# Transformer block: layer norm, latent causal attention and tanh feed-forward

A Trainium2 kernel in raw Bass, and a series of changes to it. Each change is traced through the code, then its result is given.

The kernel takes NB batches through a software pipeline. Each engine runs a prelude, then steps (k, s) with four steps to a batch, with the middle batches inside `Fori`, and then a tail. In one step pe forms scores for one head group and dve finds their row maxima, while for earlier groups pool negates the maxima in three bf16 parts, act takes the exponentials and pe forms the outputs. The spare slots listed in `FILLS` share the one PSUM bank `sh_ps` for projections, transposes and the feed-forward layer. sp loads `xin` and `xres`, stacks the bf16 parts and stores `xo` by DMA. Order between engines comes from counting semaphores, most of whose targets are computed from the batch and step numbers.

## The inputs

The reference program's inputs, by name, type and shape:

~~~text
L0_attn_x: float32 [32, 512, 256]
L0_attn_W_dq: float32 [64, 256]
L0_attn_W_uq: float32 [256, 64]
L0_attn_W_dkv: float32 [64, 256]
L0_attn_W_uk: float32 [256, 64]
L0_attn_W_uv: float32 [256, 64]
L0_attn_W_o: float32 [256, 256]
L0_ffn_weight: float32 [256, 256]
L0_ffn_aux_weight1: float32 [256, 256]
L0_ffn_aux_weight2: float32 [256, 256]
L0_ffn_bias: float32 [256]
~~~

## The kernel

This version passes the check below.

~~~python
from contextlib import ExitStack
import concourse.bass as bass
from concourse import mybir
F32 = mybir.dt.float32
BF16 = mybir.dt.bfloat16
ALU = mybir.AluOpType
ACT = mybir.ActivationFunctionType
P = 128
NH, HS = 16, 16
HQ = 4
NQ = NH // HQ
PARTS = 6
ROWS = PARTS * HS
Q_PART = (0, 0, 1, 1, 0, 2)
K_PART = (0, 1, 0, 1, 2, 0)
PAIRS = 5
UNITS = 10
EPS = 1e-5
MASKED = -3.0e38
FILLS = (
    (0, 0, "A xT0"), (0, 1, "A xT1"), (0, 2, "M 0"), (0, 3, "A down"), (0, 4, "A qk0"),
    (1, 0, "A qk1"), (1, 1, "A qk2"), (1, 2, "A qk3"), (1, 2, "M 1"), (1, 3, "D y0"), (1, 4, "D y1"),
    (2, 0, "D y2"), (2, 1, "D y3"), (2, 2, "M 2"), (2, 3, "A v0"), (2, 4, "A v1"),
    (3, 1, "D xT0"), (3, 2, "D xT1"), (3, 2, "M 3"), (3, 3, "D f0"), (3, 4, "D f1"),
)
Y_SLOTS = [f[:2] for f in FILLS if f[2][:3] == "D y"]
A_FILLS = [f[2] for f in FILLS if f[2][0] == "A"]
D_FILLS = [f[2] for f in FILLS if f[2][0] == "D"]
def block_kernel(nc, x, w_down, w_uq, w_uqT, w_uk, w_dq, w_uv, w_oT, w_1T, w_a1, w_a2, bias, out):
    NB, T, C = x.shape
    NT = T // P
    CT = C // P
    L = w_uk.shape[1]
    SCALE = float(HS) ** -0.5
    assert (NT, CT, L) == (4, 2, 64)
    def known(k):
        return isinstance(k, int)
    def fills(k):
        return [f[2] for f in FILLS if not (f[2][0] == "A" and known(k) and k == NB - 1)
                and not (f[2][0] == "D" and known(k) and k == 0)]
    def fill_no(k, name):
        if known(k) and k == -1:
            return A_FILLS.index(name)
        base = len(A_FILLS)
        if known(k) and k == 0:
            return base + fills(0).index(name)
        base += len(fills(0))
        if known(k) and k == NB:
            return base + len(FILLS) * (NB - 2) + len(fills(NB - 1)) + D_FILLS.index(name)
        return (k - 1) * len(FILLS) + base + fills(k).index(name)
    def wait(eng, sem, value):
        if not known(value) or value > 0:
            eng.wait_ge(sem, value)
    def wait_apart(eng, sem, value, constant):
        eng.wait_ge(sem, value)
        if not known(value):
            eng.wait_ge(constant, 1)
    with ExitStack() as ctx:
        def sb(name, shape, dt=F32):
            return ctx.enter_context(nc.sbuf_tensor(name, shape, dt))
        def pb(name, shape, dt=F32):
            return ctx.enter_context(nc.psum_tensor(name, shape, dt))
        def sem(name):
            return ctx.enter_context(nc.semaphore(name))
        wd = sb("wd", [P, CT, P])
        wuq = sb("wuq", [P, CT, L])
        wuk = sb("wuk", [P, CT, L])
        wdq = sb("wdq", [L, C])
        wuv = sb("wuv", [P, CT, L])
        woT = sb("woT", [P, CT, C])
        w1T = sb("w1T", [P, CT, C])
        wa1 = sb("wa1", [P, CT, C])
        wa2 = sb("wa2", [P, CT, C])
        gqk = sb("gqk", [L, L])
        m1T = sb("m1T", [P, CT, C])
        wf = sb("wf", [P, CT, C])
        wq = sb("wq", [P, C])
        wk = sb("wk", [P, C])
        wv = sb("wv", [P, C])
        bias_b = sb("bias_b", [P, 2, C])
        ident = sb("ident", [P, P])
        ident_b = sb("ident_b", [P, P], BF16)
        causal = sb("causal", [P, T])
        after = sb("after", [P, 2, P], BF16)
        half = sb("half", [P, NT])
        xin = sb("xin", [P, NT, C])
        xres = sb("xres", [P, NT, C])
        stats = sb("stats", [P, NT, 6])
        mv = sb("mv", [P, NT, 2])
        ve = sb("ve", [P, NT])
        rstd = sb("rstd", [P, NT])
        shift = sb("shift", [P, NT])
        nshift = sb("nshift", [P, NT])
        xn = sb("xn", [P, NT, C])
        xnT = sb("xnT", [P, CT, T])
        downT = sb("downT", [P, T])
        part = [[sb(f"{n}part{i}", [P, 2, T], BF16) for i in range(3)] for n in "qk"]
        rest = [[sb(f"{n}rest{g}", [P, T]) for g in range(2)] for n in "qk"]
        qs = [sb(f"qs{i}", [P, NH, T], BF16) for i in range(2)]
        ks = [sb(f"ks{i}", [P, NH, T], BF16) for i in range(2)]
        vv = [sb(f"vv{i}", [P, NT, NH, 32]) for i in range(2)]
        mx = sb("mx", [P, NQ, NT, HQ])
        scrap = sb("scrap", [P, 2, T])
        nm = sb("nm", [P, 2, NT, 3, HQ], BF16)
        nr = sb("nr", [P, 2, 2, NT, HQ])
        nmT = sb("nmT", [3 * HQ, 2, T], BF16)
        probs = [sb(f"probs{u}", [P, 2, T]) for u in range(PAIRS)]
        yT = sb("yT", [P, NQ, T])
        rden = sb("rden", [P, 2, NH])
        yb = sb("yb", [P, NT, C])
        x1 = sb("x1", [P, NT, C])
        stats2 = sb("stats2", [P, NT, 6])
        mv2 = sb("mv2", [P, NT, 2])
        ve2 = sb("ve2", [P, NT])
        rstd2 = sb("rstd2", [P, NT])
        shift2 = sb("shift2", [P, NT])
        nshift2 = sb("nshift2", [P, NT])
        xn2 = sb("xn2", [P, NT, C])
        xn2T = sb("xn2T", [P, CT, T])
        hb = sb("hb", [P, 2, 2, C])
        th = sb("th", [P, 2, 2, C])
        xo = sb("xo", [P, 2, 2, C])
        st_ps = pb("st_ps", [P, 2, 2, T])
        s_ps = pb("s_ps", [P, 2, T])
        pv_ps = pb("pv_ps", [P, T])
        sh_ps = pb("sh_ps", [P, T])
        sh_bf = sh_ps[:].bitcast(BF16)
        w_in = sem("w_in")
        consts = sem("consts")
        tri0 = sem("tri0")
        prep_mm = sem("prep_mm")
        prep_out = sem("prep_out")
        x_in = sem("x_in")
        r_in = sem("r_in")
        stat1, mv1 = sem("stat1"), sem("mv1")
        pool1 = sem("pool1")
        xn_ok = sem("xn_ok")
        filled = sem("filled")
        emptied = sem("emptied")
        hi_ok = sem("hi_ok")
        mid_ok = sem("mid_ok")
        low_ok = sem("low_ok")
        stacked = sem("stacked")
        s_full = sem("s_full")
        s_read = sem("s_read")
        neg = sem("neg")
        max_in = [sem(f"max_in{i}") for i in range(2)]
        st_full = sem("st_full")
        exp_ok = sem("exp_ok")
        pv_ok = sem("pv_ok")
        yT_ok = sem("yT_ok")
        rden_ok = sem("rden_ok")
        x1_ok = sem("x1_ok")
        stat2, mv2_ok = sem("stat2"), sem("mv2_ok")
        pool2 = sem("pool2")
        xn2_ok = sem("xn2_ok")
        th_ok = sem("th_ok")
        xo_ok = sem("xo_ok")
        xo_out = [sem(f"xo_out{i}") for i in range(2)]
        N_W = 12
        block = ctx.enter_context(nc.Block())
        def programme(eng, prelude, step, tail):
            prelude()
            step(-1, 3, 1)
            for s in range(4):
                step(0, s, 0)
            with eng.Fori(0, (NB - 4) // 2) as i:
                for odd in range(2):
                    for s in range(4):
                        step(i * 2 + 1 + odd, s, 1 - odd)
            for k in range(NB - 3, NB):
                for s in range(4):
                    step(k, s, k % 2)
            step(NB, 0, 0)
            tail()
        def has(k, s):
            if not known(k):
                return True, True, True
            n = 4 * k + s
            return 0 <= n - 1 < NQ * NB, 0 <= n < NQ * NB, 0 <= n + 1 < NQ * NB
        def has_pv(k, s):
            return not known(k) or 0 <= 4 * k + s - 2 < NQ * NB
        def has_batch(b):
            return not known(b) or 0 <= b < NB
        def jobs(k):
            if not known(k):
                return True, True
            return 0 <= k < NB - 1, 1 <= k < NB
        def step_fills(k, s, u):
            if known(k) and k in (-1, NB):
                return []
            return [f[2] for f in FILLS if f[:2] == (s, u) and f[2] in fills(k)]
        @block.sync
        def _(sp):
            def load_x(b):
                wait(sp, xn_ok, b)
                sp.dma_start(xin[:], x[b].rearrange("(t p) c -> p t c", p=P)).then_inc(x_in, 16)
            def load_res(b):
                sp.dma_start(xres[:], x[b].rearrange("(t p) c -> p t c", p=P)).then_inc(r_in, 16)
            def stack_parts(b, par, which):
                stack, order = ((qs, Q_PART), (ks, K_PART))[which]
                if which == 0:
                    wait(sp, st_full, (b - 1) * (PAIRS * NQ))
                for r, p in sorted(enumerate(order), key=lambda a: a[1]):
                    sp.wait_ge((hi_ok, mid_ok, low_ok)[p], b * 4 + 2 * (which + 1))
                    sp.dma_start(stack[par][HS * r:HS * (r + 1), :, :], part[which][p][:])\
                        .then_inc(stacked, 16)
            def max_rows(k, s, par):
                sp.wait_ge(emptied, fill_no(k, f"M {s}") + 1)
                sp.dma_start(qs[par][ROWS:ROWS + 3, HQ * s:HQ * (s + 1), :], nmT[:, s % 2, :])\
                    .then_inc(max_in[s % 2], 16)
            def store(b, f):
                sp.wait_ge(xo_ok, b * 2 + (f + 1))
                sp.dma_start(out[b, 2 * f * P:2 * (f + 1) * P, :].rearrange("(t p) c -> p t c", p=P),
                             xo[:, f]).then_inc(xo_out[f], 16)
            def prelude():
                load_x(0)
                for dst, src in ((wd, w_down), (wuq, w_uq), (wuk, w_uk), (wuv, w_uv), (woT, w_oT),
                                 (w1T, w_1T), (wa1, w_a1), (wa2, w_a2)):
                    sp.dma_start(dst[:], src.rearrange("(t p) n -> p t n", p=P)).then_inc(w_in, 16)
                sp.dma_start(wdq[:], w_dq).then_inc(w_in, 16)
                for t in range(2):
                    sp.dma_start(bias_b[:, t, :], bias.partition_broadcast(P)).then_inc(w_in, 16)
                sp.wait_ge(consts, 1)
                sp.dma_start(wq[0:L, :], w_uqT).then_inc(w_in, 16)
                load_x(1)
                stack_parts(0, 0, 0)
                stack_parts(0, 0, 1)
            def step(k, s, par):
                _, mt, _ = has(k, s)
                a, d = jobs(k)
                if s == 0 and mt:
                    if has_batch(k + 2):
                        load_x(k + 2)
                    if d:
                        load_res(k - 1)
                if s == 1 and a:
                    stack_parts(k + 1, 1 - par, 0)
                if mt:
                    max_rows(k, s, par)
                if s == 1 and a:
                    stack_parts(k + 1, 1 - par, 1)
                if s == 3 and d:
                    store(k - 1, 0)
                    store(k - 1, 1)
            def tail():
                load_res(NB - 1)
                store(NB - 1, 0)
                store(NB - 1, 1)
                for f in range(2):
                    sp.wait_ge(xo_out[f], 16 * NB)
            programme(sp, prelude, step, tail)
        @block.gpsimd
        def _(pool):
            def prelude():
                for t in (wk, wv, wq, ident, ident_b, causal, after):
                    nc.gpsimd.memset(t[:], 0.0)
                for i in range(2):
                    for t in (qs[i], ks[i], vv[i]):
                        nc.gpsimd.memset(t[:], 0.0)
                nc.gpsimd.memset(half[:], -0.5).then_inc(tri0, 1)
                pool.wait_ge(tri0, 1)
                for i in range(2):
                    nc.gpsimd.memset(ks[i][ROWS:ROWS + 3, :, :], 1.0).then_inc(tri0, 1)
                    pool.wait_ge(tri0, i + 2)
                for i in range(2):
                    nc.gpsimd.memset(vv[i][:, :, :, HS:HS + 1], 1.0)
                for t in (ident, ident_b):
                    nc.gpsimd.affine_select(out=t[:], in_=t[:], compare_op=ALU.not_equal, fill=1.0, base=0,
                                            pattern=[[-1, P]], channel_multiplier=1)
                nc.gpsimd.affine_select(out=after[:], in_=after[:], compare_op=ALU.is_ge, fill=MASKED, base=0,
                                        pattern=[[0, 2], [1, P]], channel_multiplier=-1)
                tri = causal[:, T - P:T]
                nc.gpsimd.affine_select(out=tri, in_=tri, compare_op=ALU.is_ge, fill=MASKED, base=0,
                                        pattern=[[-1, P]], channel_multiplier=1).then_inc(consts, 1)
                norm1(0)
                for j in range(4):
                    low(0, j)
            def norm(b, src, into, mean_var, done, chain, ok, tmp):
                ve_, rstd_, shift_, nshift_ = tmp
                wait_apart(pool, done, b + 1, consts)
                nc.gpsimd.tensor_scalar(ve_[:], mean_var[:, :, 1], 1.0, EPS, ALU.mult, ALU.add)\
                    .then_inc(chain, 1)
                pool.wait_ge(chain, b * 4 + 1)
                nc.gpsimd.tensor_tensor(rstd_[:], ve_[:], half[:], ALU.pow).then_inc(chain, 1)
                pool.wait_ge(chain, b * 4 + 2)
                nc.gpsimd.tensor_tensor(shift_[:], mean_var[:, :, 0], rstd_[:], ALU.mult).then_inc(chain, 1)
                wait_apart(pool, chain, b * 4 + 3, consts)
                nc.gpsimd.tensor_scalar(nshift_[:], shift_[:], -1.0, 1.0, ALU.mult, ALU.mult)\
                    .then_inc(chain, 1)
                wait_apart(pool, chain, b * 4 + 4, consts)
                for t in range(NT):
                    last = nc.gpsimd.tensor_scalar(into[:, t, :], src[:, t, :], rstd_[:, t:t + 1],
                                                   nshift_[:, t:t + 1], ALU.mult, ALU.add)
                last.then_inc(ok, 1)
            def norm1(b):
                norm(b, xin, xn, mv, mv1, pool1, xn_ok, (ve, rstd, shift, nshift))
            def norm2(b):
                norm(b, x1, xn2, mv2, mv2_ok, pool2, xn2_ok, (ve2, rstd2, shift2, nshift2))
            def low(b, j):
                which, g = j // 2, j % 2
                pool.wait_ge(mid_ok, b * 4 + (j + 1))
                nc.gpsimd.tensor_tensor(part[which][2][:, g, :], rest[which][g][:], part[which][1][:, g, :],
                                        ALU.subtract).then_inc(low_ok, 1)
            def negate(n, s):
                i = s % 2
                m = mx[:, s, :, :]
                wait_apart(pool, s_read, n * UNITS + UNITS, consts)
                nc.gpsimd.tensor_scalar(nm[:, i, :, 0, :], m, -1.0, 1.0, ALU.mult, ALU.mult).then_inc(neg, 1)
                pool.wait_ge(neg, n * 5 + 1)
                nc.gpsimd.tensor_tensor(nr[:, i, 0], m, nm[:, i, :, 0, :], ALU.add).then_inc(neg, 1)
                wait_apart(pool, neg, n * 5 + 2, consts)
                nc.gpsimd.tensor_scalar(nm[:, i, :, 1, :], nr[:, i, 0], -1.0, 1.0, ALU.mult, ALU.mult)\
                    .then_inc(neg, 1)
                pool.wait_ge(neg, n * 5 + 3)
                nc.gpsimd.tensor_tensor(nr[:, i, 1], nr[:, i, 0], nm[:, i, :, 1, :], ALU.add).then_inc(neg, 1)
                wait_apart(pool, neg, n * 5 + 4, consts)
                nc.gpsimd.tensor_scalar(nm[:, i, :, 2, :], nr[:, i, 1], -1.0, 1.0, ALU.mult, ALU.mult)\
                    .then_inc(neg, 1)
            def add_residual(k, t):
                b = k - 1
                pool.wait_ge(emptied, fill_no(k, f"D y{t}") + 1)
                if t == 0:
                    pool.wait_ge(r_in, b * 16 + 16)
                nc.gpsimd.tensor_tensor(x1[:, t, :], yb[:, t, :], xres[:, t, :], ALU.add)\
                    .then_inc(x1_ok, 1)
            def add_ffn(b, f):
                pool.wait_ge(th_ok, b * 2 + (f + 1))
                wait(pool, xo_out[f], b * 16)
                nc.gpsimd.tensor_tensor(xo[:, f], x1[:, 2 * f:2 * f + 2, :], th[:, f], ALU.add)\
                    .then_inc(xo_ok, 1)
            def step(k, s, par):
                st, mt, _ = has(k, s)
                a, d = jobs(k)
                n = k * 4 + s
                for u in range(PAIRS):
                    if u == 0 and mt:
                        negate(n, s)
                    if a and s == 1 and u < 4:
                        low(k + 1, u)
                    if d and (s, u) in Y_SLOTS:
                        add_residual(k, Y_SLOTS.index((s, u)))
                    if d and (s, u) == (2, 4):
                        norm2(k - 1)
                    if (s, u) == (3, 3) and has_batch(k + 2):
                        norm1(k + 2)
                    if d and (s, u) == (3, 4):
                        add_ffn(k - 1, 0)
                        add_ffn(k - 1, 1)
            def tail():
                for t in range(NT):
                    add_residual(NB, t)
                norm2(NB - 1)
                add_ffn(NB - 1, 0)
                add_ffn(NB - 1, 1)
            programme(pool, prelude, step, tail)
        @block.scalar
        def _(act):
            def copy_out(k, name, dst, src):
                act.wait_ge(filled, fill_no(k, name) + 1)
                nc.scalar.activation(dst, src, ACT.Copy).then_inc(emptied, 1)
            def hi(k, j):
                which, g = j // 2, j % 2
                act.wait_ge(filled, fill_no(k, f"A qk{j}") + 1)
                if j == 0:
                    wait(act, stacked, (k + 1) * (16 * 2 * PARTS))
                nc.scalar.activation(part[which][0][:, g, :], sh_ps[:], ACT.Copy).then_inc(hi_ok, 1)
            def mid(k, j):
                which, g = j // 2, j % 2
                act.wait_ge(emptied, fill_no(k, f"A qk{j}") + 1)
                nc.scalar.activation(part[which][1][:, g, :], rest[which][g][:], ACT.Copy).then_inc(mid_ok, 1)
            def values(k, f, par):
                copy_out(k, f"A v{f}", vv[par][:, 2 * f:2 * f + 2, :, 0:HS],
                         sh_ps[:].rearrange("p (t h d) -> p t h d", t=2, h=NH))
            def prelude():
                copy_out(-1, "A xT0", xnT[:, 0, :], sh_ps[:])
                copy_out(-1, "A xT1", xnT[:, 1, :], sh_ps[:])
                copy_out(-1, "A down", downT[:], sh_ps[:])
                for j in range(4):
                    hi(-1, j)
                    mid(-1, j)
                act.wait_ge(consts, 1)
                values(-1, 0, 0)
                values(-1, 1, 0)
            def exp(n, s, u):
                pair = (n - 1) * PAIRS + u
                act.wait_ge(st_full, pair + 1)
                wait(act, pv_ok, (n - 2) * 3 + (1, 1, 2, 2, 3)[u])
                nc.scalar.activation(probs[u][:], st_ps[:, (s + 1 + u) % 2, :, :], ACT.Exp, scale=SCALE)\
                    .then_inc(exp_ok, 1)
            def outputs(k, s, n):
                act.wait_ge(pv_ok, (n - 2) * 3 + 3)
                if s == 2 and jobs(k)[1]:
                    act.wait_ge(filled, fill_no(k, "D y3") + 1)
                nc.scalar.activation(yT[:, (s - 2) % NQ, :], pv_ps[:], ACT.Copy).then_inc(yT_ok, 1)
            def tanh(k, f):
                act.wait_ge(emptied, fill_no(k, f"D f{f}") + 1)
                nc.scalar.activation(th[:, f], hb[:, f], ACT.Tanh).then_inc(th_ok, 1)
            def step(k, s, par):
                st, mt, _ = has(k, s)
                a, d = jobs(k)
                n = k * 4 + s
                for u in range(PAIRS):
                    if st:
                        exp(n, s, u)
                    if u == 2 and has_pv(k, s):
                        outputs(k, s, n)
                    if u == 2 and a and s == 1:
                        mid(k, 2)
                        hi(k, 3)
                    if u == 2 and d and s == 3:
                        copy_out(k, "D xT1", xn2T[:, 1, :], sh_ps[:])
                    if u == 2 and mt:
                        act.wait_ge(filled, fill_no(k, f"M {s}") + 1)
                        nc.scalar.activation(nmT[:, s % 2, :], sh_bf[0:3 * HQ, 0:T], ACT.Copy)\
                            .then_inc(emptied, 1)
                    if a and (s, u) == (0, 0):
                        copy_out(k, "A xT0", xnT[:, 0, :], sh_ps[:])
                    if a and (s, u) == (0, 1):
                        copy_out(k, "A xT1", xnT[:, 1, :], sh_ps[:])
                    if a and (s, u) == (0, 3):
                        copy_out(k, "A down", downT[:], sh_ps[:])
                    if a and (s, u) == (0, 4):
                        hi(k, 0)
                    if a and s == 1 and u < 2:
                        mid(k, u)
                        hi(k, u + 1)
                    if a and (s, u) == (1, 3):
                        mid(k, 3)
                    if a and s == 2 and u >= 3:
                        values(k, u - 3, 1 - par)
                    if d and (s, u) == (3, 1):
                        copy_out(k, "D xT0", xn2T[:, 0, :], sh_ps[:])
                    if d and (s, u) == (3, 4):
                        tanh(k, 0)
                        tanh(k, 1)
            def tail():
                outputs(NB, 1, 4 * NB + 1)
                copy_out(NB, "D xT0", xn2T[:, 0, :], sh_ps[:])
                copy_out(NB, "D xT1", xn2T[:, 1, :], sh_ps[:])
                tanh(NB, 0)
                tanh(NB, 1)
            programme(act, prelude, step, tail)
        @block.vector
        def _(dve):
            def prep(i, dst, src):
                dve.wait_ge(prep_mm, i + 1)
                nc.vector.tensor_copy(dst, src).then_inc(prep_out, 1)
            def statistics(src, tiles, st_, done):
                for t in tiles:
                    last = nc.vector.bn_stats(st_[:, t, :], src[:, t, :])
                if tiles[-1] == NT - 1:
                    last.then_inc(done, 1)
            def aggregate(b, st_, done, mean_var, ok):
                wait_apart(dve, done, b + 1, consts)
                for t in range(NT):
                    last = nc.vector.bn_aggr(mean_var[:, t, :], st_[:, t, :])
                last.then_inc(ok, 1)
            def stats1(b):
                dve.wait_ge(x_in, b * 16 + 16)
                wait(dve, xn_ok, b)
                statistics(xin, range(NT), stats, stat1)
            def left(k, j):
                which, g = j // 2, j % 2
                dve.wait_ge(hi_ok, k * 4 + (4 + j + 1))
                nc.vector.tensor_tensor(rest[which][g][:], sh_ps[:], part[which][0][:, g, :], ALU.subtract)\
                    .then_inc(emptied, 1)
            def unit(n, s, i):
                wait_apart(dve, s_full, n * UNITS + (i + 1), consts)
                for hh, t, at in unit_parts(i):
                    last = nc.vector.tensor_tensor_reduce(
                        scrap[:, i % 2, at:at + P * (t + 1)], s_ps[:, i % 2, at:at + P * (t + 1)],
                        causal[:, T - P * (t + 1):T], 1.0, MASKED, ALU.add, ALU.max,
                        mx[:, s, t, hh:hh + 1])
                last.then_inc(s_read, 1)
            def normalise(k, t):
                b = k - 1
                y = sh_ps[:].rearrange("p (h e) -> p h e", h=NH)
                dve.wait_ge(filled, fill_no(k, f"D y{t}") + 1)
                nc.vector.reciprocal(rden[:, t % 2, :], y[:, :, HS]).then_inc(rden_ok, 1)
                dve.wait_ge(rden_ok, b * NT + (t + 1))
                nc.vector.tensor_tensor(yb[:, t, :].rearrange("p (h d) -> p h d", h=NH), y[:, :, 0:HS],
                                        rden[:, t % 2, :].unsqueeze(2).to_broadcast([P, NH, HS]), ALU.mult)\
                    .then_inc(emptied, 1)
            def stats2_(b, tiles):
                dve.wait_ge(x1_ok, b * NT + (tiles[-1] + 1))
                statistics(x1, tiles, stats2, stat2)
            def add_bias(k, f):
                dve.wait_ge(filled, fill_no(k, f"D f{f}") + 1)
                nc.vector.tensor_tensor(hb[:, f], sh_ps[:].rearrange("p (t c) -> p t c", t=2), bias_b[:],
                                        ALU.add).then_inc(emptied, 1)
            def prelude():
                dve.wait_ge(consts, 1)
                prep(0, gqk[:], st_ps[0:L, 0, 0, 0:L])
                prep(1, wk[L:P, :], st_ps[L:P, 0, 1, 0:C])
                prep(2, wv[L:P, :], st_ps[L:P, 1, 0, 0:C])
                prep(3, m1T[:], st_ps[:, 1, 1, :].rearrange("p (t c) -> p t c", t=CT))
                prep(4, wf[:], s_ps[:, 0, :].rearrange("p (t c) -> p t c", t=CT))
                stats1(0)
                aggregate(0, stats, stat1, mv, mv1)
                for j in range(4):
                    left(-1, j)
            def step(k, s, par):
                _, _, ss = has(k, s)
                a, d = jobs(k)
                for u in range(PAIRS):
                    if ss:
                        for i in (2 * u, 2 * u + 1):
                            unit(k * 4 + (s + 1), (s + 1) % NQ, i)
                    if a and (s, u) == (0, 4):
                        left(k, 0)
                    if a and s == 1 and u < 3:
                        left(k, u + 1)
                    if d and (s, u) in Y_SLOTS:
                        normalise(k, Y_SLOTS.index((s, u)))
                    if d and (s, u) == (2, 2):
                        stats2_(k - 1, [0, 1])
                    if d and (s, u) == (2, 3):
                        stats2_(k - 1, [2, 3])
                        aggregate(k - 1, stats2, stat2, mv2, mv2_ok)
                    if (s, u) == (3, 1) and has_batch(k + 2):
                        stats1(k + 2)
                    if (s, u) == (3, 2) and has_batch(k + 2):
                        aggregate(k + 2, stats, stat1, mv, mv1)
                    if d and s == 3 and u >= 3:
                        add_bias(k, u - 3)
            def tail():
                for t in range(NT):
                    normalise(NB, t)
                stats2_(NB - 1, range(NT))
                aggregate(NB - 1, stats2, stat2, mv2, mv2_ok)
                add_bias(NB, 0)
                add_bias(NB, 1)
            programme(dve, prelude, step, tail)
        @block.tensor
        def _(pe):
            mm = nc.tensor.matmul
            def prelude():
                pe.wait_ge(w_in, 16 * N_W)
                pe.wait_ge(consts, 1)
                for c in range(CT):
                    last = mm(st_ps[0:L, 0, 0, 0:L], wuq[:, c, :], wuk[:, c, :], start=c == 0, stop=c == CT - 1)
                last.then_inc(prep_mm, 1)
                pe.wait_ge(prep_out, 1)
                mm(st_ps[L:P, 0, 1, 0:C], gqk[:], wdq[:], start=True, stop=True).then_inc(prep_mm, 1)
                for c in range(CT):
                    last = mm(st_ps[L:P, 1, 0, 0:C], wuv[:, c, :], woT[:, c, :], start=c == 0, stop=c == CT - 1)
                last.then_inc(prep_mm, 1)
                for m in range(CT):
                    for c in range(CT):
                        last = mm(st_ps[:, 1, 1, C * m:C * (m + 1)], wa1[:, c, P * m:P * (m + 1)], w1T[:, c, :],
                                  start=c == 0, stop=c == CT - 1)
                last.then_inc(prep_mm, 1)
                pe.wait_ge(prep_out, 4)
                for m in range(CT):
                    for c in range(CT):
                        last = mm(s_ps[:, 0, C * m:C * (m + 1)], m1T[:, c, P * m:P * (m + 1)], wa2[:, c, :],
                                  start=c == 0, stop=c == CT - 1)
                last.then_inc(prep_mm, 1)
                pe.wait_ge(prep_out, 5)
                for name in A_FILLS:
                    fill(-1, name, 0)
            def fill(k, name, s):
                wait(pe, emptied, fill_no(k, name))
                kind, i = name[:-1], int(name[-1]) if name[-1].isdigit() else 0
                if name[:3] == "A x":
                    if i == 0:
                        pe.wait_ge(xn_ok, k + 2)
                    for t in range(NT):
                        last = nc.tensor.transpose(sh_ps[:, P * t:P * (t + 1)], xn[:, t, P * i:P * (i + 1)],
                                                   ident[:])
                elif name == "A down":
                    for c in range(CT):
                        last = mm(sh_ps[:], wd[:, c, :], xnT[:, c, :], start=c == 0, stop=c == CT - 1)
                elif name[:3] == "A q":
                    w, g = (wq, wk)[i // 2], i % 2
                    last = mm(sh_ps[:], w[:, P * g:P * (g + 1)], downT[:], start=True, stop=True)
                elif name[:3] == "A v":
                    for t in range(2):
                        at = P * (2 * i + t)
                        last = mm(sh_ps[:, C * t:C * (t + 1)], downT[:, at:at + P], wv[:], start=True, stop=True)
                elif name[:1] == "M":
                    pe.wait_ge(neg, (k * 4 + s) * 5 + 5)
                    for t in range(NT):
                        last = nc.tensor.transpose(sh_bf[0:3 * HQ, P * t:P * (t + 1)],
                                                   nm[:, s % 2, t, :, :].rearrange("p i h -> p (i h)"), ident_b[:])
                elif name[:3] == "D y":
                    pe.wait_ge(yT_ok, k * 4)
                    for q in range(NQ):
                        last = nc.tensor.transpose(sh_ps[:, P * q:P * (q + 1)], yT[:, q, P * i:P * (i + 1)],
                                                   ident[:])
                elif name[:3] == "D x":
                    if i == 0:
                        pe.wait_ge(xn2_ok, k)
                    for t in range(NT):
                        last = nc.tensor.transpose(sh_ps[:, P * t:P * (t + 1)], xn2[:, t, P * i:P * (i + 1)],
                                                   ident[:])
                else:
                    for t in range(2):
                        at = P * (2 * i + t)
                        for c in range(CT):
                            last = mm(sh_ps[:, C * t:C * (t + 1)], xn2T[:, c, at:at + P], wf[:, c, :],
                                      start=c == 0, stop=c == CT - 1)
                last.then_inc(filled, 1)
            def transposed_scores(k, s, u, par):
                q, sp_, pair = (s - 1) % NQ, (1 - par if s == 0 else par), (k * 4 + (s - 1)) * PAIRS + u
                if u == 0:
                    pe.wait_ge(max_in[(s - 1) % 2], k * 32 + (16 * (s // 2 + 1) if s % 2 else 16 * (s // 2)))
                wait(pe, exp_ok, pair - 1)
                for bank in range(2):
                    to = st_ps[:, (s + 1 + u) % 2, bank, :]
                    at_diagonal, masks = {0: (to[:, 0:P], 1), 1: (to[:, 0:2 * P], 2), 2: (
                        to.rearrange("p (x y) -> p x y", x=2)[:, :, 0:P], 2)}[u // 2]
                    mm(at_diagonal, ident_b[:], after[:, 0:masks, :], start=True, stop=False,
                       skip_group_check=True)
                    for b_, at, hh, j in pair_parts(u):
                        if b_ == bank:
                            h = HQ * q + hh
                            last = mm(to[:, at:at + T - P * j], ks[sp_][:, h, P * j:P * (j + 1)],
                                      qs[sp_][:, h, P * j:T], start=False, stop=True, skip_group_check=True)
                last.then_inc(st_full, 1)
            def scores(k, s, i, par):
                q, sp_, n = (s + 1) % NQ, (1 - par if s == NQ - 1 else par), k * 4 + (s + 1)
                if q == 0 and i == 0:
                    pe.wait_ge(stacked, (k + 2) * (16 * 2 * PARTS))
                wait(pe, s_read, n * UNITS + (i - 1))
                for hh, t, at in unit_parts(i):
                    h = HQ * q + hh
                    last = mm(s_ps[:, i % 2, at:at + P * (t + 1)], qs[sp_][0:ROWS, h, P * t:P * (t + 1)],
                              ks[sp_][0:ROWS, h, 0:P * (t + 1)], start=True, stop=True)
                last.then_inc(s_full, 1)
            def outputs(k, s, lag, tiles, par):
                q, vp, n = (s - lag) % NQ, (1 - par if s < lag else par), k * 4 + (s - lag)
                u = {0: 1, 1: 3, 2: 4}[tiles[0]]
                pe.wait_ge(exp_ok, n * PAIRS + (u + 1))
                if tiles[0] == 0:
                    wait(pe, yT_ok, n)
                for j in tiles:
                    for hh in range(HQ):
                        u, bank, at = next((u, b_, a_) for u in range(PAIRS) for b_, a_, h_, j_ in pair_parts(u)
                                           if (h_, j_) == (hh, j))
                        last = mm(pv_ps[32 * hh:32 * (hh + 1), P * j:T], vv[vp][:, j, HQ * q + hh, :],
                                  probs[u][:, bank, at:at + T - P * j], start=j == 0, stop=j == 2,
                                  skip_group_check=True)
                last.then_inc(pv_ok, 1)
            def step(k, s, par):
                st, _, ss = has(k, s)
                for u in range(PAIRS):
                    if st:
                        transposed_scores(k, s, u, par)
                    if ss:
                        scores(k, s, 2 * u, par)
                    if u == 0 and has_pv(k, s):
                        outputs(k, s, 2, [1, 3], par)
                    if u == 1 and has_pv(k, s):
                        outputs(k, s, 2, [2], par)
                    if u == 3 and st:
                        outputs(k, s, 1, [0], par)
                    if ss:
                        scores(k, s, 2 * u + 1, par)
                    for name in step_fills(k, s, u):
                        fill(k, name, s)
            def tail():
                outputs(NB, 1, 2, [1, 3], 0)
                outputs(NB, 1, 2, [2], 0)
                for name in D_FILLS:
                    fill(NB, name, 0)
            programme(pe, prelude, step, tail)
def pair_parts(u):
    if u < 2:
        return [(b, 0, 2 * u + b, 0) for b in range(2)]
    if u < 4:
        return [(b, at, 2 * (u - 2) + b, j) for b in range(2) for at, j in ((0, 3), (P, 1))]
    return [(b, 2 * P * i, 2 * b + i, 2) for b in range(2) for i in range(2)]
def unit_parts(i):
    a, i = 2 * (i // 5), i % 5
    if i < 2:
        return [(a + i, 3, 0)]
    if i < 4:
        return [(a + i - 2, 2, 0), (a + i - 2, 0, 3 * P)]
    return [(a, 1, 0), (a + 1, 1, 2 * P)]
def kernel(L0_attn_x, L0_attn_W_dq, L0_attn_W_uq, L0_attn_W_dkv, L0_attn_W_uk, L0_attn_W_uv, L0_attn_W_o,
           L0_ffn_weight, L0_ffn_aux_weight1, L0_ffn_aux_weight2, L0_ffn_bias):
    import numpy as np
    import concourse.bacc as bacc
    from concourse.bass_utils import run_bass_kernel_spmd
    x, w_dq, w_uq, w_dkv, w_uk, w_uv, w_o, w1, a1, a2, bias = (np.asarray(a) for a in (
        L0_attn_x, L0_attn_W_dq, L0_attn_W_uq, L0_attn_W_dkv, L0_attn_W_uk, L0_attn_W_uv, L0_attn_W_o,
        L0_ffn_weight, L0_ffn_aux_weight1, L0_ffn_aux_weight2, L0_ffn_bias))
    lat, c = w_dq.shape
    def spread(w):
        return np.ascontiguousarray(w.reshape(lat, 8, 2, HS).transpose(0, 2, 3, 1).reshape(lat, c))
    arrays = {
        "x": x, "w_down": np.concatenate([w_dq, w_dkv]).T, "w_uq": w_uq, "w_uqT": spread(w_uq.T), "w_uk": w_uk,
        "w_dq": spread(w_dq), "w_uv": w_uv, "w_oT": w_o.T, "w_1T": w1.T, "w_a1": a1, "w_a2": a2, "bias": bias,
    }
    arrays = {name: np.ascontiguousarray(a) for name, a in arrays.items()}
    nc = bacc.Bacc("TRN2", target_bir_lowering=False, num_devices=1)
    args = [nc.dram_tensor(name, a.shape, mybir.dt.from_np(a.dtype), kind="ExternalInput").ap()
            for name, a in arrays.items()]
    out = nc.dram_tensor("out", x.shape, F32, kind="ExternalOutput").ap()
    block_kernel(nc, *args, out)
    r = run_bass_kernel_spmd(nc, [arrays], core_ids=[0])
    return r.results[0]["out"]
~~~

## The check

Each version is built for the chip and then run in the instruction-level simulator with its race detector on. The run must end, and the outputs must be finite and agree with the reference within bounds. A version can fail by a data race (a PSUM bank conflict among them), a semaphore race, a deadlock, NaN or inf, wrong values, a read of memory that it has not written, or a refusal by the build. The simulator fills memory that was never written with NaN and refuses most reads of bytes that still belong to an earlier tile.

## Change 1, to the kernel above

~~~diff
--- before.py
+++ after.py
@@ -51,10 +51,10 @@
     def wait(eng, sem, value):
         if not known(value) or value > 0:
             eng.wait_ge(sem, value)
-    def wait_apart(eng, sem, value, constant):
+    def wait_apart(eng, sem, value, passed):
         eng.wait_ge(sem, value)
         if not known(value):
-            eng.wait_ge(constant, 1)
+            eng.sem_inc(passed, 1)
     with ExitStack() as ctx:
         def sb(name, shape, dt=F32):
             return ctx.enter_context(nc.sbuf_tensor(name, shape, dt))
@@ -126,6 +126,8 @@
         sh_ps = pb("sh_ps", [P, T])
         sh_bf = sh_ps[:].bitcast(BF16)
         w_in = sem("w_in")
+        dve_passed = sem("dve_passed")
+        pool_passed = sem("pool_passed")
         consts = sem("consts")
         tri0 = sem("tri0")
         prep_mm = sem("prep_mm")
@@ -248,10 +250,11 @@
                 store(NB - 1, 0)
                 store(NB - 1, 1)
                 for f in range(2):
-                    sp.wait_ge(xo_out[f], 16 * NB)
+                    sp.wait_ge(xo_out[f], 16 + 16 * NB)
             programme(sp, prelude, step, tail)
         @block.gpsimd
         def _(pool):
+            passed = pool_passed
             def prelude():
                 for t in (wk, wv, wq, ident, ident_b, causal, after):
                     nc.gpsimd.memset(t[:], 0.0)
@@ -273,22 +276,24 @@
                 tri = causal[:, T - P:T]
                 nc.gpsimd.affine_select(out=tri, in_=tri, compare_op=ALU.is_ge, fill=MASKED, base=0,
                                         pattern=[[-1, P]], channel_multiplier=1).then_inc(consts, 1)
+                for f in range(2):
+                    pool.sem_inc(xo_out[f], 16)
                 norm1(0)
                 for j in range(4):
                     low(0, j)
             def norm(b, src, into, mean_var, done, chain, ok, tmp):
                 ve_, rstd_, shift_, nshift_ = tmp
-                wait_apart(pool, done, b + 1, consts)
+                wait_apart(pool, done, b + 1, passed)
                 nc.gpsimd.tensor_scalar(ve_[:], mean_var[:, :, 1], 1.0, EPS, ALU.mult, ALU.add)\
                     .then_inc(chain, 1)
                 pool.wait_ge(chain, b * 4 + 1)
                 nc.gpsimd.tensor_tensor(rstd_[:], ve_[:], half[:], ALU.pow).then_inc(chain, 1)
                 pool.wait_ge(chain, b * 4 + 2)
                 nc.gpsimd.tensor_tensor(shift_[:], mean_var[:, :, 0], rstd_[:], ALU.mult).then_inc(chain, 1)
-                wait_apart(pool, chain, b * 4 + 3, consts)
+                wait_apart(pool, chain, b * 4 + 3, passed)
                 nc.gpsimd.tensor_scalar(nshift_[:], shift_[:], -1.0, 1.0, ALU.mult, ALU.mult)\
                     .then_inc(chain, 1)
-                wait_apart(pool, chain, b * 4 + 4, consts)
+                wait_apart(pool, chain, b * 4 + 4, passed)
                 for t in range(NT):
                     last = nc.gpsimd.tensor_scalar(into[:, t, :], src[:, t, :], rstd_[:, t:t + 1],
                                                    nshift_[:, t:t + 1], ALU.mult, ALU.add)
@@ -305,16 +310,16 @@
             def negate(n, s):
                 i = s % 2
                 m = mx[:, s, :, :]
-                wait_apart(pool, s_read, n * UNITS + UNITS, consts)
+                wait_apart(pool, s_read, n * UNITS + UNITS, passed)
                 nc.gpsimd.tensor_scalar(nm[:, i, :, 0, :], m, -1.0, 1.0, ALU.mult, ALU.mult).then_inc(neg, 1)
                 pool.wait_ge(neg, n * 5 + 1)
                 nc.gpsimd.tensor_tensor(nr[:, i, 0], m, nm[:, i, :, 0, :], ALU.add).then_inc(neg, 1)
-                wait_apart(pool, neg, n * 5 + 2, consts)
+                wait_apart(pool, neg, n * 5 + 2, passed)
                 nc.gpsimd.tensor_scalar(nm[:, i, :, 1, :], nr[:, i, 0], -1.0, 1.0, ALU.mult, ALU.mult)\
                     .then_inc(neg, 1)
                 pool.wait_ge(neg, n * 5 + 3)
                 nc.gpsimd.tensor_tensor(nr[:, i, 1], nr[:, i, 0], nm[:, i, :, 1, :], ALU.add).then_inc(neg, 1)
-                wait_apart(pool, neg, n * 5 + 4, consts)
+                wait_apart(pool, neg, n * 5 + 4, passed)
                 nc.gpsimd.tensor_scalar(nm[:, i, :, 2, :], nr[:, i, 1], -1.0, 1.0, ALU.mult, ALU.mult)\
                     .then_inc(neg, 1)
             def add_residual(k, t):
@@ -443,6 +448,7 @@
             programme(act, prelude, step, tail)
         @block.vector
         def _(dve):
+            passed = dve_passed
             def prep(i, dst, src):
                 dve.wait_ge(prep_mm, i + 1)
                 nc.vector.tensor_copy(dst, src).then_inc(prep_out, 1)
@@ -452,7 +458,7 @@
                 if tiles[-1] == NT - 1:
                     last.then_inc(done, 1)
             def aggregate(b, st_, done, mean_var, ok):
-                wait_apart(dve, done, b + 1, consts)
+                wait_apart(dve, done, b + 1, passed)
                 for t in range(NT):
                     last = nc.vector.bn_aggr(mean_var[:, t, :], st_[:, t, :])
                 last.then_inc(ok, 1)
@@ -466,7 +472,7 @@
                 nc.vector.tensor_tensor(rest[which][g][:], sh_ps[:], part[which][0][:, g, :], ALU.subtract)\
                     .then_inc(emptied, 1)
             def unit(n, s, i):
-                wait_apart(dve, s_full, n * UNITS + (i + 1), consts)
+                wait_apart(dve, s_full, n * UNITS + (i + 1), passed)
                 for hh, t, at in unit_parts(i):
                     last = nc.vector.tensor_tensor_reduce(
                         scrap[:, i % 2, at:at + P * (t + 1)], s_ps[:, i % 2, at:at + P * (t + 1)],
~~~

The change makes wait_apart increment pool_passed or dve_passed instead of waiting on consts, has pool add 16 to each xo_out[f] in its prelude, and raises sp's last waits to 16 + 16 * NB. Two things are to be checked: whether add_ffn's wait on xo_out[f] covers the store that last read xo[:, f], and whether wait_apart's sem_inc keeps each register-valued wait ahead of its instruction.

`add_ffn(b, f)` on pool writes `xo[:, f]`, one buffer per half, and `store(b - 1, f)` on sp is its last reader. Pool's 16 and stores 0 to b - 2 already make b * 16, so `wait(pool, xo_out[f], b * 16)` does not count store b - 1. sp issues that store in step (b, 3) and `load_res(b)` behind it. Both have 128 partitions outermost and so use all 16 DMA engines. The Trainium skill's page "DMA: Bandwidth & Descriptors" states that an engine's semaphore increment lands only after its every earlier write. `add_residual(b + 1, 0)` waits for `r_in` at b * 16 + 16 ahead of `add_ffn(b, f)`, so the store has finished. The NB stores and pool's 16 meet sp's 16 + 16 * NB.

`eng.wait_ge(sem, value)` still precedes the instruction on its engine, with `eng.sem_inc(passed, 1)` between them inside `Fori`. No line waits on `pool_passed` or `dve_passed`. Of the constants that pool's prelude sets, the instructions behind these waits read `half` and `causal`. Pool's prelude holds `pool.wait_ge(tri0, 1)` for `half`, and dve's prelude holds `dve.wait_ge(consts, 1)` for `causal`.

Verdict: it passes the check.

Result: the version passed the check.

## Change 2, on top of change 1

~~~diff
--- before.py
+++ after.py
@@ -250,7 +250,7 @@
                 store(NB - 1, 0)
                 store(NB - 1, 1)
                 for f in range(2):
-                    sp.wait_ge(xo_out[f], 16 + 16 * NB)
+                    sp.wait_ge(xo_out[f], 16 * NB)
             programme(sp, prelude, step, tail)
         @block.gpsimd
         def _(pool):
~~~

The change lowers sp's last wait on each xo_out[f] from 16 + 16 * NB to 16 * NB, leaving pool's prelude increment of 16 in place. Two things are to be checked: whether add_ffn's wait of b * 16 on xo_out[f] covers every earlier store that reads xo[:, f], and whether sp's tail passes only after store(NB - 1, 0) and store(NB - 1, 1) have landed in out.

`store(b - 1, f)` is the last reader of `xo[:, f]` before `add_ffn(b, f)` writes it. Pool's 16 and stores 0 to b - 2 already make b * 16, so that wait leaves store b - 1 uncounted. sp issues `load_res(b)` behind the store, both over 128 partitions and all 16 engines. The Trainium skill's page "DMA: Bandwidth & Descriptors" states that when a later descriptor of a queue completes, an earlier one on that engine has finished reading. Pool waits for `r_in` at b * 16 + 16 before `add_ffn(b, f)`, so this place holds.

Each `xo_out[f]` receives 16 from pool and 16 from each of NB stores, 16 + 16 * NB in all. Pool's share and stores 0 to NB - 2 make 16 + 16 * (NB - 1), which equals 16 * NB. sp's last wait can therefore pass without the increments of `store(NB - 1, 0)` or `store(NB - 1, 1)`. Pool's last wait, (NB - 1) * 16, is lower, and `load_res(NB - 1)` precedes both stores. The program ends with the last increments, and the last batch of `out`, awaited by no engine.

Verdict: it fails with a semaphore race.

Result: the version failed with a semaphore race.

~~~text
SemaphoreRace: The program ends on core 0 but no engine of the core is ordered after these semaphore increments. Wait for each on core 0 before the program ends (a plain Pool drain also waits for Pool's own DMAs):
  semaphore $136 xo_out0: SP (I-388) (incremented it to 528)
  semaphore $137 xo_out1: SP (I-390) (incremented it to 528)
~~~

## Change 3, on top of change 1

~~~diff
--- before.py
+++ after.py
@@ -250,7 +250,7 @@
                 store(NB - 1, 0)
                 store(NB - 1, 1)
                 for f in range(2):
-                    sp.wait_ge(xo_out[f], 16 + 16 * NB)
+                    sp.wait_ge(xo_out[f], 16 * NB)
             programme(sp, prelude, step, tail)
         @block.gpsimd
         def _(pool):
@@ -276,8 +276,6 @@
                 tri = causal[:, T - P:T]
                 nc.gpsimd.affine_select(out=tri, in_=tri, compare_op=ALU.is_ge, fill=MASKED, base=0,
                                         pattern=[[-1, P]], channel_multiplier=1).then_inc(consts, 1)
-                for f in range(2):
-                    pool.sem_inc(xo_out[f], 16)
                 norm1(0)
                 for j in range(4):
                     low(0, j)
~~~

The change removes pool's prelude increment of 16 on each xo_out[f] and lowers sp's last wait on it to 16 * NB. Two things are to be checked: whether the NB stores of each half alone bring xo_out[f] to exactly the count sp's tail awaits, and whether add_ffn's wait of b * 16 holds until store(b - 1, f) has finished reading xo[:, f].

sp calls `store(k - 1, 0)` and `store(k - 1, 1)` where `s == 3 and d`, and `jobs` makes d true for 1 <= k < NB. `Fori` covers k = 1 to NB - 4 and `range(NB - 3, NB)` the rest, so the steps issue stores 0 to NB - 2 and the tail issues store NB - 1. That is NB stores for each half, each with `.then_inc(xo_out[f], 16)`, and no other line adds to the semaphore. The sum is 16 * NB, so sp's last wait is reachable and passes only on the full count of every store.

`store(b, f)` first waits for `xo_ok` at b * 2 + (f + 1). `xo_ok` grows by one for each `add_ffn`, so that store cannot start while pool stands at `wait(pool, xo_out[f], b * 16)`. Only stores 0 to b - 1 can have added by then, 16 each, and b * 16 needs every one of them in full. `store(b - 1, f)` has therefore finished with `xo[:, f]`. For b = 0 the buffer has no earlier reader, and the target 0 is met at once.

Verdict: it passes the check.

Result: the version passed the check.

## Change 4, on top of change 3

~~~diff
--- before.py
+++ after.py
@@ -250,7 +250,7 @@
                 store(NB - 1, 0)
                 store(NB - 1, 1)
                 for f in range(2):
-                    sp.wait_ge(xo_out[f], 16 * NB)
+                    sp.wait_ge(xo_out[f], 16 + 16 * NB)
             programme(sp, prelude, step, tail)
         @block.gpsimd
         def _(pool):
~~~

The change raises sp's last wait on each xo_out[f] from 16 * NB to 16 + 16 * NB and alters nothing else. Two things are to be checked: whether add_ffn's wait of b * 16 agrees with the count xo_out[f] holds once store(b - 1, f) has landed, and whether all increments of xo_out[f] over the run add up to the value sp's tail awaits.

`add_ffn(b, f)` overwrites `xo[:, f]` behind `wait(pool, xo_out[f], b * 16)`. Only `store` adds to `xo_out[f]`, 16 a call, and `store(b, f)` cannot start until `add_ffn(b, f)` has raised `xo_ok` to b * 2 + (f + 1). While pool waits, the adders are stores 0 to b - 1, so b * 16 is reached exactly when `store(b - 1, f)` has landed. This place holds, and for b = 0 nothing needs waiting for.

sp issues stores 0 to NB - 2 in the steps with `s == 3 and d`, and store NB - 1 in its tail. That makes NB stores for each half and 16 * NB increments over the whole program. The tail then runs `sp.wait_ge(xo_out[f], 16 + 16 * NB)`, beginning with f = 0. Both last stores stand before it in sp's stream and are already issued. When they land, `xo_out[0]` holds 16 * NB, which is 16 short, and neither pool nor any other engine has a line that adds to it. sp stays at this wait with no increment left to come, so the run cannot end.

Verdict: it deadlocks.

Result: the version deadlocked.

~~~text
DeadlockException: Deadlock detected!
simulate(): machine quiescent with 5 timeline(s) still parked — deadlock:
  The program has branches, so an instruction said to be still to come may never run.
  Core 0: SP is stuck at I-392 (EventSemaphore, just after kernel.py:216): xo_out0 (Sem136) is 512 and must be >= 528. Everything found on this core that adds to it has run; SP I-388 (DMACopy, kernel.py:216) is the last in program order.
  Core 0: PL is stuck at I-6383 (EventSemaphore, just after kernel.py:333): barrier_Pool_Activation_PE_DVE_SP_gather (Sem96) is 3 and must be >= 4. SP I-6380 (Drain, just after kernel.py:216) would add 1, but comes 2 instructions after I-392, where SP is stuck.
[cut]
~~~

## Change 5, on top of change 1

~~~diff
--- before.py
+++ after.py
@@ -331,7 +331,7 @@
                     .then_inc(x1_ok, 1)
             def add_ffn(b, f):
                 pool.wait_ge(th_ok, b * 2 + (f + 1))
-                wait(pool, xo_out[f], b * 16)
+                pool.wait_ge(xo_out[f], b * 16 + 16)
                 nc.gpsimd.tensor_tensor(xo[:, f], x1[:, 2 * f:2 * f + 2, :], th[:, f], ALU.add)\
                     .then_inc(xo_ok, 1)
             def step(k, s, par):
@@ -458,7 +458,7 @@
                 if tiles[-1] == NT - 1:
                     last.then_inc(done, 1)
             def aggregate(b, st_, done, mean_var, ok):
-                wait_apart(dve, done, b + 1, passed)
+                wait_apart(dve, done, b + 1, consts)
                 for t in range(NT):
                     last = nc.vector.bn_aggr(mean_var[:, t, :], st_[:, t, :])
                 last.then_inc(ok, 1)
@@ -472,7 +472,7 @@
                 nc.vector.tensor_tensor(rest[which][g][:], sh_ps[:], part[which][0][:, g, :], ALU.subtract)\
                     .then_inc(emptied, 1)
             def unit(n, s, i):
-                wait_apart(dve, s_full, n * UNITS + (i + 1), passed)
+                wait_apart(dve, s_full, n * UNITS + (i + 1), consts)
                 for hh, t, at in unit_parts(i):
                     last = nc.vector.tensor_tensor_reduce(
                         scrap[:, i % 2, at:at + P * (t + 1)], s_ps[:, i % 2, at:at + P * (t + 1)],
~~~

The change makes add_ffn always wait for xo_out[f] to reach b * 16 + 16, and has aggregate and unit pass consts to wait_apart, which increments it, in place of dve_passed. Two things are to be checked: whether consts may take increments from dve as well as pool while other engines wait on it, and whether add_ffn(b, f)'s count is reachable before store(b, f).

Pool adds one to `consts`, with the prelude's last `affine_select`. sp, act, dve and pe each wait in their preludes for `consts` to reach 1, and no line waits for more. With `consts` passed in, dve adds to it through `eng.sem_inc(passed, 1)` only where `value` is not known, which is inside `Fori`. dve gets there after its own `dve.wait_ge(consts, 1)`, which pool's increment alone can satisfy. Every increment from dve therefore lands on a count of at least 1 and lets no wait pass before the constants are ready.

`add_ffn(b, f)` now needs 16 + b * 16. Pool's prelude gave 16 through `pool.sem_inc(xo_out[f], 16)`, so `add_ffn(0, f)` needs no store. For a later b the rest comes from stores 0 to b - 1, and `store(b - 1, f)`, which sp issues in step (b, 3), a batch ahead of pool's `add_ffn(b, f)`, holds one wait, for `xo_ok` at (b - 1) * 2 + (f + 1), which the earlier `add_ffn(b - 1, f)` raises. `store(b, f)` is not needed, and the count shows that `store(b - 1, f)` has landed. The total, 16 + 16 * NB, equals sp's last wait.

Verdict: it passes the check.

Result: the version passed the check.

## Change 6, on top of change 3

~~~diff
--- before.py
+++ after.py
@@ -329,7 +329,7 @@
                     .then_inc(x1_ok, 1)
             def add_ffn(b, f):
                 pool.wait_ge(th_ok, b * 2 + (f + 1))
-                wait(pool, xo_out[f], b * 16)
+                pool.wait_ge(xo_out[f], b * 16 + 16)
                 nc.gpsimd.tensor_tensor(xo[:, f], x1[:, 2 * f:2 * f + 2, :], th[:, f], ALU.add)\
                     .then_inc(xo_ok, 1)
             def step(k, s, par):
~~~

The change makes add_ffn wait unconditionally for xo_out[f] to reach b * 16 + 16 instead of b * 16 when that is positive. Two things are to be checked: whether every increment add_ffn(b, f) awaits comes from work that does not need that call's own xo_ok, and whether sp's tail wait of 16 * NB matches the total that the stores add to xo_out[f].

`add_ffn(b, f)` raises `xo_ok` with the `tensor_tensor` that stands behind its wait on `xo_out[f]`. The only line that adds to `xo_out[f]` is `.then_inc(xo_out[f], 16)` in `store`, and `store(b, f)` begins with `sp.wait_ge(xo_ok, b * 2 + (f + 1))`. Stores 0 to b - 1 give b * 16, so the target b * 16 + 16 needs `store(b, f)` itself.

The first call is `add_ffn(0, 0)`, in step k = 1, s = 3, u = 4. Pool waits there for `xo_out[0]` to reach 16 while it is 0. The 16 would come from `store(0, 0)`, where sp waits for `xo_ok` to reach 1 while it is 0. That 1 would come from `add_ffn(0, 0)`, where pool stands, so the circle is closed. Pool never reaches `negate(8, 0)`, so pe's fill "M 0" of k = 2 waits for `neg` to reach 45, and dve and act run dry behind it.

At the second place NB stores would add 16 * NB, which equals sp's last wait, but sp never gets beyond its first store.

Verdict: it deadlocks.

Result: the version deadlocked.

~~~text
DeadlockException: Deadlock detected!
simulate(): machine quiescent with 15 timeline(s) still parked — deadlock:
  Core 0: PL waits for SP, SP waits for PL.
  The program has branches, so an instruction said to be still to come may never run.
  Core 0: PL is stuck at I-753 (TensorTensor, kernel.py:333): xo_out0 (Sem136) is 0 and must be >= 16. SP I-206 (DMACopy, kernel.py:216) would add 16, but SP is stuck at it; 5 more instructions would add to it.
  Core 0: SP is stuck at I-206 (DMACopy, kernel.py:216): xo_ok (Sem135) is 0 and must be >= 1. PL I-753 (TensorTensor, kernel.py:333) would add 1, but PL is stuck at it; 11 more instructions would add to it.
  Core 0: DVE is stuck at I-2740 (EventSemaphore, just before kernel.py:475): s_full (Sem119) is 96 and must be >= 97. PE I-3858 (Matmult, kernel.py:633) adds 1 on each pass of its
~~~
